# Norm correction terms pre-summed in bf16 before the ones-matmul, weight squares moved to the scalar engine, and one ring slot's block sums moved to the vector engine

A Trainium2 kernel in raw Bass for eight cores, reviewed for correctness before it was run.

## The reference

~~~python
import numpy as np
import jax
import jax.numpy as jnp
def _softmax(x, axis=-1):
    return jax.nn.softmax(x, axis=axis)
def _gelu(x):
    return jax.nn.gelu(x, approximate=True)
def _silu(x):
    return jax.nn.silu(x)
def _sigmoid(x):
    return jax.nn.sigmoid(x)
def _layernorm(x, axis=-1, eps=1e-5):
    m = jnp.mean(x, axis=axis, keepdims=True)
    v = jnp.var(x, axis=axis, keepdims=True)
    return (x - m) / jnp.sqrt(v + eps)
def _scatter_add(tgt, idx, src, axis=0):
    return tgt.at[idx].add(src)
def _segment_sum(src, seg, n):
    return jax.ops.segment_sum(src, seg, n)
kernel_name = 'mk_seq_postln_d1_jaxref_1024_9d717e'
def setup_inputs(seed: int = 0):
    np.random.seed(seed)
    _w = jnp.asarray
    def _L0_attn_setup():
        import jax, jax.numpy as jnp
        import numpy as np
        import math
        NUM_RFS = 1024
        DIM = 1024
        OUT_DIM = 1024
        B, S = (4, 2048)
        def _rfs(xw, ab, AB, gs):
            dot_products = jnp.einsum('...d,rd->...r', xw, ab[:, None] * gs)
            correction = (0.5 * jnp.sum(xw * xw, axis=-1))[..., None] * (ab * ab)
            return 1.0 / math.sqrt(NUM_RFS) * AB * jnp.exp(dot_products - correction)
        key = jax.random.key(seed)
        k1, k2, k3, k4 = jax.random.split(key, 4)
        x = jax.random.normal(k1, (B, S, DIM), dtype=jnp.float32) * 0.03
        input_weights = jax.random.normal(k2, (OUT_DIM, DIM), dtype=jnp.float32) * 0.03
        xis = jax.random.uniform(k3, (NUM_RFS,), dtype=jnp.float32) * 0.5
        proj_matrix = jax.random.normal(k4, (NUM_RFS, DIM), dtype=jnp.float32)
        return {'x': x, 'input_weights': input_weights, 'xis': xis, 'proj_matrix': proj_matrix}
    _L0_attn_in = _L0_attn_setup()
    def _L0_ffn_setup():
        import jax, jax.numpy as jnp
        import numpy as np
        DIM = 1024
        HIDDEN = 3072
        SCALE = 1.0 / 127.0
        def _dequant(w_int, dtype):
            return w_int.astype(dtype) * jnp.asarray(SCALE, dtype)
        key = jax.random.key(seed)
        k_x, k_g, k_u, k_d = jax.random.split(key, 4)
        x = jax.random.normal(k_x, (4, 2048, DIM), dtype=jnp.float32)
        w_gate = jax.random.randint(k_g, (HIDDEN, DIM), -127, 128, dtype=jnp.int32)
        w_up = jax.random.randint(k_u, (HIDDEN, DIM), -127, 128, dtype=jnp.int32)
        w_down = jax.random.randint(k_d, (DIM, HIDDEN), -127, 128, dtype=jnp.int32)
        return {'x': x, 'w_gate': w_gate, 'w_up': w_up, 'w_down': w_down}
    _L0_ffn_in = _L0_ffn_setup()
    _d = {
        "L0_attn_x": _L0_attn_in["x"],
        "L0_attn_input_weights": _L0_attn_in["input_weights"],
        "L0_attn_xis": _L0_attn_in["xis"],
        "L0_attn_proj_matrix": _L0_attn_in["proj_matrix"],
        "L0_ffn_w_gate": _L0_ffn_in["w_gate"],
        "L0_ffn_w_up": _L0_ffn_in["w_up"],
        "L0_ffn_w_down": _L0_ffn_in["w_down"],
    }
    _x0 = _d["L0_attn_x"]
    _d["L0_attn_x"] = jax.random.normal(jax.random.fold_in(jax.random.key(seed), 1), (2, 8192, 1024), dtype=_x0.dtype)
    del _x0
    return _d
def reference(L0_attn_x, L0_attn_input_weights, L0_attn_xis, L0_attn_proj_matrix, L0_ffn_w_gate, L0_ffn_w_up, L0_ffn_w_down):
    def _L0_attn_ref(x, input_weights, xis, proj_matrix):
        import jax, jax.numpy as jnp
        import numpy as np
        import math
        NUM_RFS = 1024
        DIM = 1024
        OUT_DIM = 1024
        B, S = (4, 2048)
        def _rfs(xw, ab, AB, gs):
            dot_products = jnp.einsum('...d,rd->...r', xw, ab[:, None] * gs)
            correction = (0.5 * jnp.sum(xw * xw, axis=-1))[..., None] * (ab * ab)
            return 1.0 / math.sqrt(NUM_RFS) * AB * jnp.exp(dot_products - correction)
        ab = xis
        AB = jnp.exp(xis)
        weights = _rfs(input_weights, ab, AB, proj_matrix)
        feats = _rfs(x, ab, AB, proj_matrix)
        return jnp.einsum('bsr,or->bso', feats, weights)
    def _L0_ffn_ref(x, w_gate, w_up, w_down):
        import jax, jax.numpy as jnp
        import numpy as np
        DIM = 1024
        HIDDEN = 3072
        SCALE = 1.0 / 127.0
        def _dequant(w_int, dtype):
            return w_int.astype(dtype) * jnp.asarray(SCALE, dtype)
        wg = _dequant(w_gate, x.dtype)
        wu = _dequant(w_up, x.dtype)
        wd = _dequant(w_down, x.dtype)
        gate = jnp.einsum('bsd,hd->bsh', x, wg)
        up = jnp.einsum('bsd,hd->bsh', x, wu)
        h = jax.nn.silu(gate) * up
        return jnp.einsum('bsh,dh->bsd', h, wd)
    x = L0_attn_x
    x = _layernorm(x + _L0_attn_ref(x, L0_attn_input_weights, L0_attn_xis, L0_attn_proj_matrix), axis=-1)
    x = _layernorm(x + _L0_ffn_ref(x, L0_ffn_w_gate, L0_ffn_w_up, L0_ffn_w_down), axis=-1)
    return x
~~~

## The kernel before

This version passed the check below.

~~~python
import math
import numpy as np
import ml_dtypes
import concourse.bass as bass
import concourse.mybir as mybir
from concourse.bass_utils import run_bass_kernel_spmd
F32 = mybir.dt.float32
BF16 = mybir.dt.bfloat16
I8 = mybir.dt.int8
AF = mybir.ActivationFunctionType
OP = mybir.AluOpType
NCORES = 8
D = 1024
H = 3072
T = 2048
TILE = 512
NT = T // TILE
NM = T // 128
DK = D // 128
RC = D // 128
HC = H // 128
HP = HC // 2
LN32 = math.log(32.0)
KB = 1024
SLOT = 7 * 1024
A_BLOCK = {1: 4, 2: 5, 3: 0, 4: 1, 5: 6, 6: 3, 7: 2}
B_BLOCK = {1: 4, 2: 0, 3: 2, 4: 3, 5: 1, 6: 6, 7: 5}
SBUF0 = 16512
ENGINES = ("sync", "gpsimd", "vector", "scalar", "tensor")
class Prog:
    def __init__(self, nc):
        self.nc = nc
        self.q = {e: [] for e in ENGINES}
        self.sem = {}
        self.count = {}
        self.waited = {}
    def counter(self, name):
        if name not in self.sem:
            self.sem[name] = self.nc.alloc_semaphore(name)
            self.count[name] = 0
        return self.sem[name]
    def wait(self, eng, *tokens):
        for tok in tokens:
            if tok is None:
                continue
            name, val = tok
            if self.waited.get((eng, name), 0) >= val:
                continue
            self.waited[eng, name] = val
            self.q[eng].append(lambda e, h=self.sem[name], v=val: e.wait_ge(h, v))
    def run(self, eng, fn, *tokens):
        self.wait(eng, *tokens)
        self.q[eng].append(fn)
    def mark(self, eng, fn, *tokens, by=1, name=None):
        self.wait(eng, *tokens)
        name = name or "s_" + eng
        h = self.counter(name)
        self.count[name] += by
        self.q[eng].append(lambda e: fn(e).then_inc(h, by))
        return name, self.count[name]
    def dma(self, eng, name, dst, src, *tokens):
        return self.mark(eng, lambda e: e.dma_start(dst, src), *tokens, by=16, name=name)
def build_nc():
    nc = bass.Bass("TRN2", target_bir_lowering=False)
    xfm_h = nc.dram_tensor("xfm", [128, NT * 4096], F32, kind="ExternalInput")
    xtok_h = nc.dram_tensor("xtok", [T, D], F32, kind="ExternalInput")
    projT_h = nc.dram_tensor("projT", [128, 8192], F32, kind="ExternalInput")
    iwT_h = nc.dram_tensor("iwT", [128, 8192], F32, kind="ExternalInput")
    wgu_h = nc.dram_tensor("wgu", [128, HC * 2048], I8, kind="ExternalInput")
    wd_h = nc.dram_tensor("wd", [128, HC * 1024], I8, kind="ExternalInput")
    t_hbm = nc.dram_tensor("t_hbm", [128, 7, 6144], BF16, kind="Internal")
    x1_hbm = nc.dram_tensor("x1_hbm", [T, D], BF16, kind="Internal")
    xisc_h = nc.dram_tensor("xisc", [128, DK], F32, kind="ExternalInput")
    out_h = nc.dram_tensor("out", [T, D], F32, kind="ExternalOutput")
    p = Prog(nc)
    def at(name, kb, cols, dt):
        return nc.alloc_sbuf_tensor_at(name, [128, cols], dt, offset=SBUF0 + int(kb * KB))
    ident = at("ident", 0, 128, BF16)
    identsrc = at("identsrc", 0.25, 128, BF16)
    mhalf = at("mhalf", 0.5, 128, BF16)
    xisc = at("xisc_sb", 1, DK, F32)
    biasx = at("biasx", 1.0625, DK, F32)
    lnst = at("lnst", 1.125, 8 * 8, F32)
    lnst2 = at("lnst2", 1.375, 8 * 16, F32)
    proj = at("proj", 2, 8192, BF16)
    iw = at("iw", 18, 8192, BF16)
    xf = at("xf", 34, NT * 4096, BF16)
    wt = at("wt", 66, 8192, BF16)
    fe = at("fe", 82, NT * 4096, BF16)
    xtok = at("xtok_sb", 114, 4 * 1024, F32)
    sqw = at("sqw", 114, 8192, BF16)
    z1 = at("z1", 130, 3 * 1024, F32)
    sqx = at("sqx", 130, 2 * 4096, BF16)
    swbc = at("swbc", 146, 1024, F32)
    sbc = at("sbc", 150, 2 * 512, F32)
    arg = at("arg", 182, 2 * 1024, F32)
    junk = at("junk", 205, 1024, BF16)
    x1k = at("x1k", 58, 4 * 1024, BF16)
    x1t = at("x1t", 2, NT * 4096, BF16)
    xsum = at("xsum", 34, 2 * 3 * 2048, BF16)
    hact = at("hact", 58, HC * 2048, BF16)
    zh = at("zh", 58, HC * 1024, F32)
    ring = at("ring", 154, 2 * SLOT, BF16)
    ebuf = at("ebuf", 182, 4 * 512, F32)
    wbuf = at("wbuf", 190, 4 * 512, F32)
    stage = [at(f"stage{i}", kb, 7 * 512, BF16) for i, kb in enumerate((198, 190))]
    zd = at("zd", 2, 8 * 1024, F32)
    tbuf = [at(f"tbuf{i}", kb, 6144, BF16) for i, kb in enumerate((154, 34, 178))]
    sbuf = [at(f"sbuf{i}", kb, 6144, BF16) for i, kb in enumerate((46, 166))]
    xres = at("xres", 190, 8 * 1024, BF16)
    junk2 = at("junk2", 206, 512, BF16)
    P = nc.alloc_psum_tensor("P", [128, 8 * 512], F32)
    def bank(b, n=1):
        return P[:, b * 512:(b + n) * 512]
    freed = {b: None for b in range(8)}
    t_xis = p.dma("sync", "ld_xis", xisc[:, :], xisc_h[:, :])
    t_src = p.mark("vector", lambda e: e.memset(identsrc[:, :], 1.0))
    t_half = p.mark("vector", lambda e: e.memset(mhalf[:, :], -0.5))
    t_bias = p.mark("vector", lambda e: e.tensor_scalar_add(biasx[:, :], xisc[:, :], -LN32), t_xis)
    def load(name, dst, src, *tokens):
        return p.dma("gpsimd", name, dst, src, *tokens)
    ld_x, ld_pj, ld_iw = {}, {}, {}
    def load_x(t, k):
        o = t * 4096 + k * 1024
        ld_x[t, k] = load(f"ld_x{t}{k}", xf[:, o:o + 1024], xfm_h[:, o:o + 1024])
    def load_pj(g, k):
        o = g * 4096 + k * 1024
        ld_pj[g, k] = load(f"ld_pj{g}{k}", proj[:, o:o + 1024], projT_h[:, o:o + 1024])
    for k in range(4):
        load_x(0, k)
        load_pj(0, k)
    t_ident = p.mark("gpsimd", lambda e: e.affine_select(
        ident[:, :], identsrc[:, :], [[-1, 128]], OP.is_equal, 0.0, base=0, channel_multiplier=1), t_src)
    for k in range(4):
        load_pj(1, k)
    def sums(view, toks, plan):
        out = {0: toks, 1: toks}
        for o, eng in zip((6, 4, 5, 3, 2), plan):
            one_sum(out, o, view, toks, eng)
        return out
    def one_sum(out, o, view, toks, eng):
        i, j, op = {6: (0, 2, OP.add), 4: (0, 1, OP.add), 5: (3, 1, OP.add),
                    3: (3, 0, OP.subtract), 2: (2, 1, OP.subtract)}[o]
        behind = {3: out.get(5), 2: out.get(6)}.get(o, ())
        d, a, b = view(o), view(i), view(j)
        n = a.shape[-1]
        step = 512 if eng == "gpsimd" else n
        for c in range(0, n, step):
            out[o] = (p.mark(eng, lambda e, c=c: e.tensor_tensor(
                d[:, c:c + step], a[:, c:c + step], b[:, c:c + step], op), *toks, *behind),)
    def slot_block(s, i, lo=0, hi=1024):
        return ring[:, s * SLOT + i * 1024 + lo:s * SLOT + i * 1024 + hi]
    ld_stage, st_stage, stage_done = {}, {}, {}
    def stage_buf(s):
        return s % 2 if s < 4 else 0
    def stage_load(s):
        b = stage_buf(s)
        free = st_stage.get(s - 2 if s < 5 else s - 1)
        ld_stage[s] = load(f"ld_stage{b}", stage[b][:, 0:2048], wd_h[:, s * 2048:(s + 1) * 2048], free)
    def stage_sums(s):
        b = stage[stage_buf(s)]
        done = sums(lambda i: b[:, i * 512:(i + 1) * 512], (ld_stage[s],), ["gpsimd"] * 5)
        stage_done[s] = [done[o][0] for o in (6, 4, 5, 3, 2)]
    def stage_store(s):
        b = stage_buf(s)
        st_stage[s] = p.dma("gpsimd" if s < 4 else "sync", f"st_stage{s if s < 4 else 4}", t_hbm[:, :, s * 512:(s + 1) * 512],
                            stage[b][:, :].rearrange("p (k n) -> p k n", k=7), *stage_done[s])
    for t in (1, 2, 3):
        for k in range(4):
            load_x(t, k)
    for k in range(4):
        ld_iw[k] = load(f"ld_iw{k}", iw[:, k * 2048:(k + 1) * 2048], iwT_h[:, k * 2048:(k + 1) * 2048])
    for s in range(2):
        stage_load(s)
    ORDER = list(range(1, HP)) + [0]
    ld_ring, w_sum = {}, {}
    def load_ring(n, *tokens):
        s = n % 2
        ld_ring[n] = load(f"ld_ring{s}", ring[:, s * SLOT:s * SLOT + 4096],
                          wgu_h[:, ORDER[n] * 4096:(ORDER[n] + 1) * 4096], *tokens)
    def ring_sums(n, w):
        w_sum[n, w] = sums(lambda i: slot_block(n % 2, i, w * 512, w * 512 + 512), (ld_ring[n],), ["gpsimd"] * 5)
    for n in range(2):
        load_ring(n)
    ld_xt = {}
    z1_read = {}
    def load_xt(i):
        s = i % 4
        first = (ld_iw[3], sw_mm[0]) if i < 4 else ()
        ld_xt[i] = p.dma("sync", f"ld_xt{s}", xtok[:, s * 1024:(s + 1) * 1024],
                         xtok_h[i * 128:(i + 1) * 128, :], *first, z1_read.get(i - 4))
    s_ready, sbc_used = {}, {}
    sq_read = {}
    t_sq = {}
    def norm_x(t):
        o = (t % 2) * 4096
        for k in range(2):
            a, b = k * 2048, (k + 1) * 2048
            t_sq[t, k] = p.mark("vector", lambda e, a=a, b=b: e.tensor_tensor(
                sqx[:, o + a:o + b], xf[:, t * 4096 + a:t * 4096 + b], xf[:, t * 4096 + a:t * 4096 + b], OP.mult),
                ld_x[t, 2 * k], ld_x[t, 2 * k + 1], sq_read.get(t - 2))
    def norm_x_mm(t, b):
        o = (t % 2) * 4096
        for dk in range(DK):
            fn = lambda e, dk=dk: e.matmul(
                bank(b), mhalf[:, :], sqx[:, o + dk * 512:o + (dk + 1) * 512], start=(dk == 0), stop=(dk == DK - 1))
            if dk < DK - 1:
                p.run("tensor", fn, t_sq[t, dk // 4], t_half, freed[b])
            else:
                sq_read[t] = p.mark("tensor", fn)
        c = (t % 2) * 512
        s_ready[t] = p.mark("scalar", lambda e: e.activation(
            sbc[:, c:c + 512], bank(b), AF.Copy), sq_read[t], sbc_used.get(t - 2))
        freed[b] = s_ready[t]
    def norm_w(k):
        a, b = k * 2048, (k + 1) * 2048
        t_sq["w", k] = p.mark("vector", lambda e: e.tensor_tensor(
            sqw[:, a:b], iw[:, a:b], iw[:, a:b], OP.mult), ld_iw[k])
    unit = [0]
    arg_used = {}
    arg_n = [0]
    t_exp = {}
    def evict_exp(ps, sb, t_s, rc, width, out, t_mm):
        s = arg_n[0] % 2
        arg_n[0] += 1
        a = arg[:, s * 1024:s * 1024 + width]
        t_arg = p.mark("vector", lambda e: e.scalar_tensor_tensor(
            a, sb, xisc[:, rc:rc + 1], ps, OP.mult, OP.add), t_mm, t_s, t_xis, arg_used.get(s))
        t_out = p.mark("scalar", lambda e: e.activation(
            out, a, AF.Exp, bias=biasx[:, rc:rc + 1], scale=xisc[:, rc:rc + 1]), t_arg, t_bias)
        arg_used[s] = t_out
        return t_arg, t_out
    def feat_mm(rc, dk, t, b, g):
        lhsT = proj[:, g * 4096 + dk * 512 + (rc % 4) * 128:g * 4096 + dk * 512 + (rc % 4) * 128 + 128]
        rhs = xf[:, t * 4096 + dk * 512:t * 4096 + (dk + 1) * 512]
        fn = lambda e: e.matmul(bank(b), lhsT, rhs, start=(dk == 0), stop=(dk == DK - 1))
        w = (ld_x[t, dk // 2], ld_pj[g, dk // 2], freed[b] if dk == 0 else None)
        if dk == DK - 1:
            return p.mark("tensor", fn, *w)
        p.run("tensor", fn, *w)
        return None
    def feat_unit(t, g, mid=None):
        b0 = 4 * (unit[0] % 2)
        unit[0] += 1
        toks = {}
        for dk in range(DK):
            if dk == 6 and mid is not None:
                mid((b0 + 7) % 8)
            for j in range(4):
                toks[j] = feat_mm(4 * g + j, dk, t, b0 + j, g)
        return b0, toks
    def feat_evict(t, g, b0, toks):
        for j in range(4):
            rc = 4 * g + j
            o = (t % 2) * 512
            freed[b0 + j], t_exp[t, rc] = evict_exp(
                bank(b0 + j), sbc[:, o:o + 512], s_ready[t], rc, 512,
                fe[:, t * 4096 + rc * 512:t * 4096 + (rc + 1) * 512], toks[j])
            sbc_used[t] = freed[b0 + j]
    t_wexp = {}
    def w_mm(rc, dk, oh, b):
        lhsT = proj[:, (rc // 4) * 4096 + dk * 512 + (rc % 4) * 128:(rc // 4) * 4096 + dk * 512 + (rc % 4) * 128 + 128]
        rhs = iw[:, dk * 1024 + oh * 512:dk * 1024 + (oh + 1) * 512]
        fn = lambda e: e.matmul(bank(b), lhsT, rhs, start=(dk == 0), stop=(dk == DK - 1))
        w = (ld_iw[dk // 2], freed[b] if dk == 0 else None)
        if dk == DK - 1:
            return p.mark("tensor", fn, *w)
        p.run("tensor", fn, *w)
        return None
    def w_unit(n, mid=None):
        b0 = 4 * (unit[0] % 2)
        unit[0] += 1
        toks = {}
        for dk in range(DK):
            for j in range(2):
                for oh in range(2):
                    toks[j] = w_mm(2 * n + j, dk, oh, b0 + 2 * j + oh)
        if mid is not None:
            mid((b0 + 4) % 8 + 2)
        return b0, toks
    sw_ready = [None]
    def w_evict(n, b0, toks):
        for j in range(2):
            rc = 2 * n + j
            t_arg, t_wexp[rc] = evict_exp(bank(b0 + 2 * j, 2), swbc[:, :], sw_ready[0], rc, 1024,
                                          wt[:, rc * 1024:(rc + 1) * 1024], toks[j])
            freed[b0 + 2 * j] = freed[b0 + 2 * j + 1] = t_arg
    sw_mm = [None]
    def norm_w_mm(b):
        for dk in range(DK):
            for h in range(2):
                fn = lambda e, dk=dk, h=h: e.matmul(
                    bank(b + h), mhalf[:, :], sqw[:, dk * 1024 + h * 512:dk * 1024 + (h + 1) * 512],
                    start=(dk == 0), stop=(dk == DK - 1))
                if dk < DK - 1 or h == 0:
                    p.run("tensor", fn, t_sq["w", dk // 2], freed[b + h])
                else:
                    sw_mm[0] = p.mark("tensor", fn)
        sw_ready[0] = p.mark("scalar", lambda e: e.activation(swbc[:, :], bank(b, 2), AF.Copy), sw_mm[0])
        freed[b] = freed[b + 1] = sw_ready[0]
    norm_x(0)
    u = feat_unit(0, 0)
    norm_x_mm(0, 7)
    feat_evict(0, 0, *u)
    norm_x(1)
    u = feat_unit(0, 1)
    feat_evict(0, 1, *u)
    u = feat_unit(1, 0, mid=lambda b: norm_x_mm(1, b))
    norm_x(2)
    feat_evict(1, 0, *u)
    u = feat_unit(1, 1)
    norm_x(3)
    feat_evict(1, 1, *u)
    u = feat_unit(2, 0, mid=lambda b: norm_x_mm(2, b))
    feat_evict(2, 0, *u)
    norm_w(0)
    norm_w(1)
    u = feat_unit(2, 1)
    feat_evict(2, 1, *u)
    norm_w(2)
    norm_w(3)
    u = feat_unit(3, 0, mid=lambda b: norm_x_mm(3, b))
    feat_evict(3, 0, *u)
    for n in range(4):
        u = w_unit(n, mid=norm_w_mm if n == 0 else None)
        if n == 0:
            for i in range(4):
                load_xt(i)
        w_evict(n, *u)
    for s in range(2):
        stage_sums(s)
        stage_store(s)
    for n in range(2):
        for w in range(2):
            ring_sums(n, w)
        stage_load(n + 2)
    for s in range(2, 4):
        stage_sums(s)
        stage_store(s)
    u = feat_unit(3, 1)
    feat_evict(3, 1, *u)
    t_mm1 = ("s_tensor", p.count["s_tensor"])
    ln_done = {}
    def ln_stats(n, z, t_z):
        c = 8 * (n % 8)
        col = lambda j: lnst[:, c + j:c + j + 1]
        t_m = p.mark("vector", lambda e: e.tensor_scalar_mul(col(1), col(0), -1.0 / D), t_z)
        t_m2 = p.mark("vector", lambda e: e.scalar_tensor_tensor(
            col(2), col(1), -1.0, col(1), OP.mult, OP.mult), t_m)
        t_v = p.mark("vector", lambda e: e.tensor_scalar_add(col(3), col(2), 1e-5), t_m2)
        def root():
            t_s = p.mark("scalar", lambda e: e.activation(junk[:, :], z, AF.Square, accum_out=col(4)), t_z)
            t_l = p.mark("scalar", lambda e: e.activation(
                col(5), col(4), AF.Ln, bias=col(3), scale=1.0 / D), t_v, t_s)
            return p.mark("scalar", lambda e: e.activation(col(6), col(5), AF.Exp, scale=-0.5), t_l)
        return col(1), col(6), root
    def attn_mm(i, oh, rc, b):
        t, m = divmod(i, 4)
        lhsT = fe[:, t * 4096 + rc * 512 + m * 128:t * 4096 + rc * 512 + (m + 1) * 128]
        rhs = wt[:, rc * 1024 + oh * 512:rc * 1024 + (oh + 1) * 512]
        fn = lambda e: e.matmul(bank(b), lhsT, rhs, start=(rc == 0), stop=(rc == RC - 1))
        w = (t_exp[t, rc], t_wexp[rc], freed[b] if rc == 0 else None)
        if rc == RC - 1 and oh == 1:
            return p.mark("tensor", fn, *w)
        p.run("tensor", fn, *w)
        return None
    ln1 = {}
    def attn(i, between=None, later=None):
        b0 = 2 * ((i + 2) % 3)
        for rc in range(RC):
            for oh in range(2):
                tok = attn_mm(i, oh, rc, b0 + oh)
        s = i % 3
        z = z1[:, s * 1024:(s + 1) * 1024]
        xt = xtok[:, (i % 4) * 1024:(i % 4 + 1) * 1024]
        c = 8 * (i % 8)
        t_z = p.mark("vector", lambda e: e.scalar_tensor_tensor(
            z, bank(b0, 2), 1.0, xt, OP.mult, OP.add, accum_out=lnst[:, c:c + 1]),
            tok, ld_xt[i], ln1.get(i - 3))
        freed[b0] = freed[b0 + 1] = t_z
        z1_read[i] = t_z
        if i + 4 < NM:
            load_xt(i + 4)
        negm, rstd, root = ln_stats(i, z, t_z)
        t_r = []
        def apply():
            o = (i % 4) * 1024
            ln1[i] = p.mark("vector", lambda e: e.tensor_scalar(
                x1k[:, o:o + 1024], z, negm, rstd, OP.add, OP.mult),
                t_r[0], t_mm1, turned.get(i - 4), st_x1.get(i - 4))
            st_x1[i] = p.dma("sync", f"st_x1{i % 4}", x1_hbm[i * 128:(i + 1) * 128, :], x1k[:, o:o + 1024], ln1[i])
        if later is not None:
            later.extend([lambda: t_r.append(root()), apply])
            return
        t_r.append(root())
        if between is not None:
            between()
        apply()
    t_x1t, turned, st_x1 = {}, {}, {}
    def turn(i, b):
        t, m = divmod(i, 4)
        pt = bank(b).bitcast(BF16)
        for dk in range(DK):
            fn = lambda e, dk=dk: e.transpose(
                pt[:, dk * 128:(dk + 1) * 128], x1k[:, (i % 4) * 1024 + dk * 128:(i % 4) * 1024 + (dk + 1) * 128], ident[:, :])
            if dk == DK - 1:
                tok = p.mark("tensor", fn)
            else:
                p.run("tensor", fn, ln1[i], t_ident, freed[b] if dk == 0 else None)
        turned[i] = tok
        dst = x1t[:, t * 4096:(t + 1) * 4096].rearrange("p (dk n) -> p dk n", dk=DK)[:, :, m * 128:(m + 1) * 128]
        src = pt.rearrange("p (dk n) -> p dk n", dk=DK)
        t_x1t[i] = freed[b] = p.mark("scalar", lambda e: e.activation(dst, src, AF.Copy), tok, t_mm1)
    x_op = {}
    def x_block(pr, i):
        if i < 4:
            row, col = ((0, 0), (1, 1), (0, 1), (1, 0))[i]
            o = (2 * pr + col) * 4096 + row * 2048
            return x1t[:, o:o + 2048]
        o = (pr * 3 + i - 4) * 2048
        return xsum[:, o:o + 2048]
    def x_sum(pr, o, eng="vector"):
        toks = tuple(t_x1t[i] for i in range(8 * pr, 8 * pr + 8)) + (t_mm1,)
        out = x_op.setdefault(pr, {0: toks, 1: toks})
        one_sum(out, o, lambda i: x_block(pr, i), toks, eng)
    last_norm = []
    x_todo = [5, 3, 4, 6, 2]
    def x_sum_next():
        x_sum(0, x_todo.pop(0))
    for i in range(NM):
        attn(i, x_sum_next if 10 <= i < 15 else None, last_norm if i == NM - 1 else None)
        if i >= 2:
            turn(i - 2, 6 + i % 2)
    t_h = {}
    eb_free, wb_free = {}, {}
    unit_pe = {}
    def hslot(s, half, tile):
        o = s * 4096 + half * 2048 + tile * 512
        return hact[:, o:o + 512]
    def product(k, n, pr, w, b, start, stop, *tokens):
        i, j = A_BLOCK[k], B_BLOCK[k]
        for dk in range(4):
            lhsT = slot_block(n % 2, i, w * 512 + dk * 128, w * 512 + (dk + 1) * 128)
            rhs = x_block(pr, j)[:, dk * 512:(dk + 1) * 512]
            fn = lambda e, dk=dk, lhsT=lhsT, rhs=rhs: e.matmul(
                bank(b), lhsT, rhs, start=(start and dk == 0), stop=(stop and dk == 3),
                skip_group_check=not start)
            if dk == 3:
                return p.mark("tensor", fn)
            p.run("tensor", fn, *w_sum[n, w][i], *x_op[pr][j], *tokens)
    def gate_up(u, n, pr, w, behind_copy=None, behind_three=None):
        s = ORDER[n]
        bB, bC, bA, bZ = range(4 * w, 4 * w + 4)
        sc = 1.0 if w == 0 else 1.0 / 16129.0
        par = w * 2 + u % 2
        eb = ebuf[:, par * 512:(par + 1) * 512]
        wb = wbuf[:, par * 512:(par + 1) * 512]
        t4 = product(4, n, pr, w, bB, True, True, freed[bB])
        c4 = p.mark("scalar", lambda e: e.activation(eb, bank(bB), AF.Copy, scale=sc), t4, eb_free.get(par))
        if behind_copy is not None:
            behind_copy()
        t5 = product(5, n, pr, w, bC, True, True, freed[bC])
        e1 = p.mark("vector", lambda e: e.scalar_tensor_tensor(eb, bank(bC), -sc, eb, OP.mult, OP.add), t5, c4)
        t1 = product(1, n, pr, w, bA, True, True, freed[bA])
        e2 = p.mark("vector", lambda e: e.scalar_tensor_tensor(eb, bank(bA), sc, eb, OP.mult, OP.add), t1, e1)
        t6 = product(6, n, pr, w, bZ, True, True, freed[bZ])
        w1 = p.mark("vector", lambda e: e.scalar_tensor_tensor(
            wb, bank(bZ), sc, eb, OP.mult, OP.add), t6, e2, wb_free.get(par), st_stage[3])
        freed[bZ] = w1
        if behind_three is not None:
            behind_three()
        t2 = product(2, n, pr, w, bB, False, True, c4)
        t3 = product(3, n, pr, w, bC, False, True, e1)
        t7 = product(7, n, pr, w, bA, True, True, e2)
        unit_pe[u] = t7
        h = {(i, j): hslot(s, i, 2 * pr + j) for i in range(2) for j in range(2)}
        late = (ln1[NM - 1],) + (tuple(st_x1[i] for i in range(NM - 4, NM)) + (turned[NM - 1],) if s == 0 else ())
        if w == 0:
            def silu(i, j, src, *tokens):
                return p.mark("scalar", lambda e: e.activation(h[i, j], src, AF.Silu, scale=1.0 / 127.0), *tokens)
            g21 = silu(1, 0, bank(bB), t2, *late)
            w2 = p.mark("vector", lambda e: e.scalar_tensor_tensor(wb, bank(bC), sc, wb, OP.mult, OP.add), t3, w1)
            g12 = silu(0, 1, bank(bC), t3, w2)
            w3 = p.mark("vector", lambda e: e.scalar_tensor_tensor(
                wb, bank(bB), -sc, wb, OP.mult, OP.add), t2, g21, w2)
            e3 = p.mark("vector", lambda e: e.scalar_tensor_tensor(eb, bank(bA), sc, eb, OP.mult, OP.add), t7, w1)
            wb_free[par] = silu(1, 1, wb, w3)
            eb_free[par] = silu(0, 0, eb, e3)
            freed[bB], freed[bC], freed[bA] = w3, g12, e3
            t_h[u] = eb_free[par]
            return
        sg = t_h[u]
        def mult(i, j, b, *tokens):
            return p.mark("vector", lambda e: e.scalar_tensor_tensor(
                h[i, j], bank(b), sc, h[i, j], OP.mult, OP.mult), sg, *tokens)
        h21 = mult(1, 0, bB, t2)
        w2 = p.mark("vector", lambda e: e.scalar_tensor_tensor(wb, bank(bC), sc, wb, OP.mult, OP.add), t3, w1)
        w3 = p.mark("vector", lambda e: e.scalar_tensor_tensor(wb, bank(bB), -sc, wb, OP.mult, OP.add), t2, w2)
        h12 = mult(0, 1, bC, t3)
        e3 = p.mark("vector", lambda e: e.scalar_tensor_tensor(eb, bank(bA), sc, eb, OP.mult, OP.add), t7, w1)
        wb_free[par] = p.mark("gpsimd", lambda e: e.tensor_tensor(h[1, 1], wb, h[1, 1], OP.mult), w3, sg)
        eb_free[par] = p.mark("gpsimd", lambda e: e.tensor_tensor(h[0, 0], eb, h[0, 0], OP.mult), e3, sg)
        freed[bB], freed[bC], freed[bA] = w3, h12, e3
        t_h[u] = (e3, eb_free[par])
    units = [(0, 0), (1, 0), (0, 1), (1, 1)] + [(n, pr) for n in range(2, HP) for pr in range(2)]
    for u, (n, pr) in enumerate(units):
        gate_up(u, n, pr, 0, *(last_norm if u == 0 else ()))
        if u == 0:
            turn(NM - 2, 6)
        if u == 1:
            x_sum(1, 3)
            x_sum(1, 4)
        gate_up(u, n, pr, 1)
        if u == 0:
            turn(NM - 1, 3)
            x_sum(1, 5)
            x_sum(1, 6, "gpsimd")
            x_sum(1, 2, "gpsimd")
        if pr == 1:
            s = n + 2 if 2 <= n < 10 else None
            if n + 2 < HP:
                load_ring(n + 2, unit_pe[u])
            if s is not None:
                stage_sums(s)
                stage_store(s)
            if n + 2 < HP:
                for w in range(2):
                    ring_sums(n + 2, w)
            if 1 <= n < 9:
                stage_load(n + 3)
    SEQ = (4, 5, 1, 3, 7, 2, 6)
    last = len(units) - 1
    ld_t, t_pe = {}, {}
    def load_t(i):
        b = i % 3
        first = {0: (unit_pe[last - 2],), 1: (unit_pe[last - 1],),
                 2: (unit_pe[last], *t_h[last])}.get(i, ())
        ld_t[i] = p.dma("sync", f"ld_t{b}", tbuf[b][:, :], t_hbm[:, B_BLOCK[SEQ[i % 7]], :],
                        *first, t_pe.get(i - 3), *st_stage.values())
    ld_xr = {}
    xr_done = {}
    def xr(row, m):
        o = ((1 - row) * 4096 if row else 0) + m * 1024
        o = row * 4096 + m * 1024
        return xres[:, o:o + 1024]
    def load_xr(pr, row, m):
        i = 8 * pr + 4 * row + m
        behind = (st_stage[11],) if row else (unit_pe[last], *t_h[last])
        ld_xr[pr, row, m] = p.dma("sync", f"ld_xr{row}{m}", xr(row, m), x1_hbm[i * 128:(i + 1) * 128, :],
                                  st_x1[i], *(behind if pr == 0 else (xr_done[0, m],)))
    for m in range(4):
        load_xr(0, 1, m)
    load_t(0)
    load_t(1)
    for m in range(4):
        load_xr(0, 0, m)
    load_t(2)
    s_op = {}
    s_used = {}
    def h_block(pr, i):
        row, col = ((0, 0), (1, 1), (0, 1), (1, 0))[i]
        return hact[:, :].rearrange("p (s h t n) -> p s h t n", s=HP, h=2, t=4)[:, :, col, 2 * pr + row, :]
    def s_sum(pr, o):
        i, j, op = {6: (0, 2, OP.add), 4: (0, 1, OP.add), 5: (3, 1, OP.add),
                    3: (3, 0, OP.subtract), 2: (2, 1, OP.subtract)}[o]
        if o < 4:
            dst = h_block(pr, o)
            behind = s_op[pr, {3: 5, 2: 6}[o]]
        else:
            b = o % 2 if o != 4 else 1
            b = {6: 0, 4: 1, 5: 0}[o]
            dst = sbuf[b][:, :].rearrange("p (s n) -> p s n", s=HP)
            behind = s_used.get(b) or unit_pe[last]
        a, c = h_block(pr, i), h_block(pr, j)
        s_op[pr, o] = p.mark("vector", lambda e: e.tensor_tensor(dst, a, c, op), behind, *h_done[pr])
    h_done = {0: t_h[last - 1], 1: t_h[last]}
    def s_view(pr, o):
        if o < 4:
            return h_block(pr, o)
        return sbuf[{6: 0, 4: 1, 5: 0}[o]][:, :].rearrange("p (s n) -> p s n", s=HP)
    def zrow(pr, row, m):
        if pr == 0:
            o = m * 2048 + row * 1024
            return zd[:, o:o + 1024].rearrange("p (c n) -> p c n", c=2)
        seg = zh[:, :].rearrange("p (s g n) -> p s g n", s=HP, g=4)
        if row == 0:
            return seg[:, 4 + 2 * m:6 + 2 * m, 2, :]
        o = m * 2048 + 1024
        return zh[:, o:o + 2 * 1024 - 512].rearrange("p (c n) -> p c n", c=3)[:, 0:3:2, :]
    def zq(pr, row, col, m):
        return zrow(pr, row, m)[:, col, :]
    st_out = {}
    part = {}
    def lcol(row, m, j):
        c = 16 * (4 * row + m) + j
        return lnst2[:, c:c + 1]
    junk_used = [None]
    def square_half(pr, row, col, m, tok):
        junk_used[0] = p.mark("scalar", lambda e: e.activation(
            junk2[:, :], zq(pr, row, col, m), AF.Square, accum_out=lcol(row, m, 2 + col)), tok, junk_used[0])
        return junk_used[0]
    def norm_out(pr, row, m, t_a, t_early, early, late, *read):
        col = lambda j: lcol(row, m, j)
        t_e = p.mark("vector", lambda e: e.tensor_scalar(
            col(4), col(2 + early), 1.0 / D, 1e-5, OP.mult, OP.add), t_early)
        t_q = square_half(pr, row, late, m, t_a)
        t_m = p.mark("vector", lambda e: e.tensor_scalar(col(5), col(0), col(1), 1.0 / D, OP.add, OP.mult), t_a)
        t_n = p.mark("vector", lambda e: e.tensor_scalar(col(6), col(0), col(1), -1.0 / D, OP.add, OP.mult), t_a)
        t_v = p.mark("vector", lambda e: e.scalar_tensor_tensor(
            col(7), col(6), col(5), col(4), OP.mult, OP.add), t_n, t_e)
        t_l = p.mark("scalar", lambda e: e.activation(
            col(8), col(2 + late), AF.Ln, bias=col(7), scale=1.0 / D), t_v, t_q)
        t_r = p.mark("scalar", lambda e: e.activation(col(9), col(8), AF.Exp, scale=-0.5), t_l)
        z = zrow(pr, row, m)
        t_o = p.mark("vector", lambda e: e.tensor_scalar(z, z, col(6), col(9), OP.add, OP.mult), t_r, *read)
        i = 8 * pr + 4 * row + m
        st_out[pr, row, m] = p.dma("sync", f"st{row}{m}", out_h[i * 128:(i + 1) * 128, :].rearrange("p (c n) -> p c n", c=2), z, t_o)
    def add(out, b, sc, other, acc, *tokens):
        if acc is None:
            return p.mark("vector", lambda e: e.scalar_tensor_tensor(
                out, bank(b), sc, other, OP.mult, OP.add), *tokens)
        return p.mark("vector", lambda e: e.scalar_tensor_tensor(
            out, bank(b), sc, other, OP.mult, OP.add, accum_out=acc), *tokens)
    def pool(out, a, c, op, *tokens):
        return p.mark("gpsimd", lambda e: e.tensor_tensor(out, a, c, op), *tokens)
    zt = {}
    def down_evict(pr, k, m, b, tok):
        z11, z12, z21, z22 = [zq(pr, i, j, m) for i in range(2) for j in range(2)]
        x0, x1 = xr(0, m), xr(1, m)
        if k == 4:
            left = (t_pe[4], s_op[0, 5]) if pr else ()
            zt[m] = {21: add(z21, b, 1.0, x1[:, 0:512], None, tok, ld_xr[pr, 1, m], *left)}
            freed[b] = zt[m][21]
            return
        q = zt[m]
        if k == 5:
            q[12] = add(z12, b, 1.0, x0[:, 512:1024], None, tok, ld_xr[pr, 0, m])
            q[11] = add(z11, b, -1.0, z21, None, q[21])
            freed[b] = q[11]
            q[22] = pool(z22, x1[:, 512:1024], x0[:, 512:1024], OP.subtract, ld_xr[pr, 0, m], ld_xr[pr, 1, m],
                         t_pe[6] if pr else None)
        elif k == 1:
            q[11] = freed[b] = add(z11, b, 1.0, z11, None, tok, q[11])
            q[22] = pool(z22, z22, z11, OP.add, q[22], q[11])
            t = pool(z11, z11, x0[:, 0:512], OP.add, q[22])
            q[11] = xr_done[pr, m] = pool(z11, z11, x1[:, 0:512], OP.subtract, t)
        elif k == 3:
            q[12] = freed[b] = add(z12, b, 1.0, z12, lcol(0, m, 1), tok, q[12])
            q["q12"] = square_half(pr, 0, 1, m, q[12])
            q[22] = pool(z22, z22, z12, OP.add, q[22], q[12])
        elif k == 7:
            q[11] = freed[b] = add(z11, b, 1.0, z11, lcol(0, m, 0), tok, q[11])
            norm_out(pr, 0, m, q[11], q["q12"], 1, 0, q[22])
        elif k == 2:
            q[21] = freed[b] = add(z21, b, 1.0, z21, lcol(1, m, 0), tok, q[21])
            q["q21"] = square_half(pr, 1, 0, m, q[21])
            q[22] = pool(z22, z22, z21, OP.subtract, q[22], q[21])
        else:
            q[22] = freed[b] = add(z22, b, 1.0, z22, lcol(1, m, 1), tok, q[22])
            norm_out(pr, 1, m, q[22], q["q21"], 0, 1)
    def down(i):
        pr, k = i // 7, SEQ[i % 7]
        o = A_BLOCK[k]
        ready = s_op[pr, o] if o > 1 else None
        view = s_view(pr, o)
        t_b = tbuf[i % 3]
        for m in range(4):
            b = (4 * i + m) % 8
            for s in range(HP):
                lhsT = view[:, s, m * 128:(m + 1) * 128]
                rhs = t_b[:, s * 512:(s + 1) * 512]
                fn = lambda e, lhsT=lhsT, rhs=rhs, s=s, b=b: e.matmul(
                    bank(b), lhsT, rhs, start=(s == 0), stop=(s == HP - 1))
                if s == HP - 1:
                    tok = p.mark("tensor", fn)
                elif s == 0:
                    p.run("tensor", fn, ld_t[i], ready, *h_done[pr], freed[b])
                else:
                    p.run("tensor", fn)
            if m == 3:
                t_pe[i] = tok
                if i + 3 < 14:
                    load_t(i + 3)
            down_evict(pr, k, m, b, tok)
        if o in (6, 4, 5):
            s_used[{6: 0, 4: 1, 5: 0}[o]] = tok
    s_sum(0, 6)
    for i in range(14):
        pr, k = i // 7, SEQ[i % 7]
        down(i)
        if k == 4:
            s_sum(pr, 4)
        elif k == 5:
            s_sum(pr, 2)
        elif k == 1:
            s_sum(pr, 5)
        elif k == 3:
            s_sum(pr, 3)
            if pr == 0:
                for m in range(4):
                    load_xr(1, 1, m)
                    load_xr(1, 0, m)
        elif k == 2 and pr == 0:
            s_sum(1, 6)
    p.wait("sync", *st_out.values())
    with nc.Block() as block:
        @block.sync
        def _(e):
            for f in p.q["sync"]:
                f(e)
        @block.gpsimd
        def _(e):
            for f in p.q["gpsimd"]:
                f(e)
        @block.vector
        def _(e):
            for f in p.q["vector"]:
                f(e)
        @block.scalar
        def _(e):
            for f in p.q["scalar"]:
                f(e)
        @block.tensor
        def _(e):
            for f in p.q["tensor"]:
                f(e)
    return nc
_NC_CACHE = None
def _get_nc():
    global _NC_CACHE
    if _NC_CACHE is None:
        _NC_CACHE = build_nc()
    return _NC_CACHE
def kernel(L0_attn_x, L0_attn_input_weights, L0_attn_xis, L0_attn_proj_matrix,
           L0_ffn_w_gate, L0_ffn_w_up, L0_ffn_w_down):
    x = np.asarray(L0_attn_x, dtype=np.float32)
    iw = np.asarray(L0_attn_input_weights, dtype=np.float32)
    xis = np.asarray(L0_attn_xis, dtype=np.float32)
    proj = np.asarray(L0_attn_proj_matrix, dtype=np.float32)
    wg = np.asarray(L0_ffn_w_gate, dtype=np.int32)
    wu = np.asarray(L0_ffn_w_up, dtype=np.int32)
    wd = np.asarray(L0_ffn_w_down, dtype=np.int32)
    def pack(mT, nchunk):
        f = mT.shape[1]
        return np.ascontiguousarray(
            mT.reshape(nchunk, 128, f).transpose(1, 0, 2).reshape(128, nchunk * f))
    xr = x.reshape(16384, D)
    xfmT = xr.T
    projT = np.ascontiguousarray(
        proj.T.reshape(DK, 128, 2, 512).transpose(1, 2, 0, 3).reshape(128, 8192))
    iwT = pack(np.ascontiguousarray(iw.T), DK)
    quads = ((0, 0), (1, 1), (0, 1), (1, 0))
    gu = np.stack([wg.astype(np.int8), wu.astype(np.int8)]).reshape(2, 2, HP, 128, 2, 4, 128)
    gu = np.stack([gu[:, i, :, :, j] for i, j in quads])
    wgu = np.ascontiguousarray(gu.transpose(5, 2, 0, 1, 4, 3).reshape(128, HC * 2048))
    wdq = wd.T.astype(np.int8).reshape(2, HP, 128, 2, 512)
    wdq = np.stack([wdq[i, :, :, j] for i, j in quads])
    wdT = np.ascontiguousarray(wdq.transpose(2, 1, 0, 3).reshape(128, HC * 1024))
    xisc = np.ascontiguousarray(xis.reshape(DK, 128).T)
    in_maps = []
    for c in range(NCORES):
        xfc = xfmT[:, c * T:(c + 1) * T].reshape(DK, 128, NT, TILE)
        xfc = np.ascontiguousarray(
            xfc.transpose(1, 2, 0, 3).reshape(128, NT * 4096))
        in_maps.append(dict(
            xfm=xfc, xtok=np.ascontiguousarray(xr[c * T:(c + 1) * T]),
            projT=projT, iwT=iwT, wgu=wgu, wd=wdT, xisc=xisc))
    nc = _get_nc()
    res = run_bass_kernel_spmd(nc, in_maps, core_ids=list(range(NCORES)))
    out = np.concatenate([res.results[c]["out"] for c in range(NCORES)], axis=0)
    return out.reshape(2, 8192, D)
~~~

## The change

The `-0.5*sum(x^2)` corrections for `x` and for `input_weights` took 8 and 16 matmuls; the change folds the squared chunks together with vector adds first, leaving 2 matmuls per token tile and 4 for the weights. The weight squares are made by the scalar engine as a Square activation to relieve the vector engine. The weight-norm matmuls are issued at `dk == 6` of the first weight unit so that `swbc` is ready earlier. The sums of ring slot 1 go to the vector engine between weight units, shortening the gpsimd queue before gate/up.

~~~diff
--- before.py
+++ after.py
@@ -177,10 +177,10 @@
     def load_ring(n, *tokens):
         s = n % 2
         ld_ring[n] = load(f"ld_ring{s}", ring[:, s * SLOT:s * SLOT + 4096],
                           wgu_h[:, ORDER[n] * 4096:(ORDER[n] + 1) * 4096], *tokens)
-    def ring_sums(n, w):
-        w_sum[n, w] = sums(lambda i: slot_block(n % 2, i, w * 512, w * 512 + 512), (ld_ring[n],), ["gpsimd"] * 5)
+    def ring_sums(n, w, eng="gpsimd"):
+        w_sum[n, w] = sums(lambda i: slot_block(n % 2, i, w * 512, w * 512 + 512), (ld_ring[n],), [eng] * 5)
     for n in range(2):
         load_ring(n)
     ld_xt = {}
     z1_read = {}
@@ -193,30 +193,36 @@
     sq_read = {}
     t_sq = {}
     def norm_x(t):
         o = (t % 2) * 4096
+        half = []
         for k in range(2):
             a, b = k * 2048, (k + 1) * 2048
-            t_sq[t, k] = p.mark("vector", lambda e, a=a, b=b: e.tensor_tensor(
+            t_q = p.mark("vector", lambda e, a=a, b=b: e.tensor_tensor(
                 sqx[:, o + a:o + b], xf[:, t * 4096 + a:t * 4096 + b], xf[:, t * 4096 + a:t * 4096 + b], OP.mult),
                 ld_x[t, 2 * k], ld_x[t, 2 * k + 1], sq_read.get(t - 2))
+            half.append(p.mark("vector", lambda e, c=o + a: e.tensor_tensor(
+                sqx[:, c:c + 1024], sqx[:, c:c + 1024], sqx[:, c + 1024:c + 2048], OP.add), t_q))
+        t_sq[t] = p.mark("vector", lambda e: e.tensor_tensor(
+            sqx[:, o:o + 1024], sqx[:, o:o + 1024], sqx[:, o + 2048:o + 3072], OP.add), *half)
     def norm_x_mm(t, b):
         o = (t % 2) * 4096
-        for dk in range(DK):
-            fn = lambda e, dk=dk: e.matmul(
-                bank(b), mhalf[:, :], sqx[:, o + dk * 512:o + (dk + 1) * 512], start=(dk == 0), stop=(dk == DK - 1))
-            if dk < DK - 1:
-                p.run("tensor", fn, t_sq[t, dk // 4], t_half, freed[b])
-            else:
-                sq_read[t] = p.mark("tensor", fn)
+        p.run("tensor", lambda e: e.matmul(bank(b), mhalf[:, :], sqx[:, o:o + 512], start=True, stop=False),
+              t_sq[t], t_half, freed[b])
+        sq_read[t] = p.mark("tensor", lambda e: e.matmul(
+            bank(b), mhalf[:, :], sqx[:, o + 512:o + 1024], start=False, stop=True))
         c = (t % 2) * 512
         s_ready[t] = p.mark("scalar", lambda e: e.activation(
             sbc[:, c:c + 512], bank(b), AF.Copy), sq_read[t], sbc_used.get(t - 2))
         freed[b] = s_ready[t]
     def norm_w(k):
         a, b = k * 2048, (k + 1) * 2048
+        t_sq["w", k] = p.mark("scalar", lambda e: e.activation(sqw[:, a:b], iw[:, a:b], AF.Square), ld_iw[k])
+    def add_w(k, far):
+        c = k * 2048
+        toks = (t_sq["w", k], t_sq["w", k + 1] if far == 2048 else None)
         t_sq["w", k] = p.mark("vector", lambda e: e.tensor_tensor(
-            sqw[:, a:b], iw[:, a:b], iw[:, a:b], OP.mult), ld_iw[k])
+            sqw[:, c:c + 1024], sqw[:, c:c + 1024], sqw[:, c + far:c + far + 1024], OP.add), *toks)
     unit = [0]
     arg_used = {}
     arg_n = [0]
     t_exp = {}
@@ -271,13 +277,13 @@
         b0 = 4 * (unit[0] % 2)
         unit[0] += 1
         toks = {}
         for dk in range(DK):
+            if dk == 6 and mid is not None:
+                mid((b0 + 4) % 8 + 2)
             for j in range(2):
                 for oh in range(2):
                     toks[j] = w_mm(2 * n + j, dk, oh, b0 + 2 * j + oh)
-        if mid is not None:
-            mid((b0 + 4) % 8 + 2)
         return b0, toks
     sw_ready = [None]
     def w_evict(n, b0, toks):
         for j in range(2):
@@ -286,15 +292,14 @@
                                           wt[:, rc * 1024:(rc + 1) * 1024], toks[j])
             freed[b0 + 2 * j] = freed[b0 + 2 * j + 1] = t_arg
     sw_mm = [None]
     def norm_w_mm(b):
-        for dk in range(DK):
+        for k in (0, 2):
             for h in range(2):
-                fn = lambda e, dk=dk, h=h: e.matmul(
-                    bank(b + h), mhalf[:, :], sqw[:, dk * 1024 + h * 512:dk * 1024 + (h + 1) * 512],
-                    start=(dk == 0), stop=(dk == DK - 1))
-                if dk < DK - 1 or h == 0:
-                    p.run("tensor", fn, t_sq["w", dk // 2], freed[b + h])
+                fn = lambda e, c=k * 2048 + h * 512, h=h, k=k: e.matmul(
+                    bank(b + h), mhalf[:, :], sqw[:, c:c + 512], start=(k == 0), stop=(k == 2))
+                if k == 0 or h == 0:
+                    p.run("tensor", fn, t_sq["w", k], freed[b + h])
                 else:
                     sw_mm[0] = p.mark("tensor", fn)
         sw_ready[0] = p.mark("scalar", lambda e: e.activation(swbc[:, :], bank(b, 2), AF.Copy), sw_mm[0])
         freed[b] = freed[b + 1] = sw_ready[0]
@@ -310,30 +315,39 @@
     feat_evict(1, 0, *u)
     u = feat_unit(1, 1)
     norm_x(3)
     feat_evict(1, 1, *u)
+    norm_w(0)
     u = feat_unit(2, 0, mid=lambda b: norm_x_mm(2, b))
     feat_evict(2, 0, *u)
-    norm_w(0)
     norm_w(1)
+    add_w(0, 1024)
     u = feat_unit(2, 1)
     feat_evict(2, 1, *u)
     norm_w(2)
     norm_w(3)
+    add_w(1, 1024)
+    add_w(0, 2048)
     u = feat_unit(3, 0, mid=lambda b: norm_x_mm(3, b))
     feat_evict(3, 0, *u)
+    for w in (2, 3):
+        add_w(w, 1024)
+    add_w(2, 2048)
     for n in range(4):
         u = w_unit(n, mid=norm_w_mm if n == 0 else None)
         if n == 0:
             for i in range(4):
                 load_xt(i)
         w_evict(n, *u)
+        if n in (1, 2):
+            ring_sums(1, n - 1, "vector")
     for s in range(2):
         stage_sums(s)
         stage_store(s)
     for n in range(2):
-        for w in range(2):
-            ring_sums(n, w)
+        if n == 0:
+            for w in range(2):
+                ring_sums(0, w)
         stage_load(n + 2)
     for s in range(2, 4):
         stage_sums(s)
         stage_store(s)
~~~

## The check

The check is the build for the chip, then a run in the instruction-level simulator with its race detector on. The run must end, and the outputs must be finite and agree with the reference within bounds. The ways it can end:

A. it passes
B. a data race: two accesses to the same memory (SBUF, PSUM or DRAM) that nothing orders, a PSUM bank conflict among them
C. a semaphore race: a wait that different increments can meet, or an increment or clear that is not ordered with a wait and can change what the wait sees
D. deadlock or hang: instructions wait on each other for ever, whether the build finds the cycle, the simulator stops, or the run times out
E. NaN or inf turns up in an output or on the way
F. wrong values: finite, but they differ from the reference by more than the check allows
G. a read of memory that was never written or still holds another tile's data, or an access out of bounds
H. the build refuses the kernel: no space, an operand or instruction that the hardware rules do not allow, or a check of the builder such as low-precision accumulation
I. the chip stops the program with an error

## The review, before the run

**Pre-summed `sqx`.** One tile is eight chunks of 512 columns. Each half add folds columns 0–1023 and 1024–2047 of its half, giving dk0+dk2 and dk1+dk3, then dk4+dk6 and dk5+dk7. The last add takes `o + 2048:o + 3072`. So `o:o+512` holds the even chunks and `o+512:o+1024` the odd ones, and the two matmuls cover all eight.

The Trainium skill's VectorE page says the pipeline drain does not make a same-engine read-after-write safe. Here each add waits: `t_q` for the half adds, `*half` for the last. Tensor waits `t_sq[t]`. Rewriting the slot two tiles later waits `sq_read.get(t - 2)`, which follows every add. The lambdas bind `a`, `b` and `c` as defaults, and `o` is constant per call.

**`sqw` (114–130 KB, shared with `xtok`).** This hand-over deserves the least trust, because writers moved to another engine and the region is soon overwritten by DMA.
- Scalar writes four 2048-column pieces, each after its `ld_iw[k]`.
- `add_w(k, 1024)` waits the scalar token, then replaces `t_sq["w", k]` with a vector token.
- `add_w(0, 2048)` comes after `add_w(1, 1024)` and waits both; `add_w(2, 2048)` likewise follows pieces 2 and 3.
- Columns 0–1023 end as dk0..3 and 4096–5119 as dk4..7. `norm_w_mm` reads `k*2048 + h*512` for k = 0 and 2, with start on 0 and stop on 2.
- The marked matmul (k=2, h=1) adds no wait, but h=0 just before it waited for `t_sq["w", 2]`.
- `load_xt` waits `sw_mm[0]`. Through tensor, that follows both final adds, hence all four scalar writes and all six vector adds.

**`iw` read by scalar.** `x1t` later covers 18–34 KB. Its writer is scalar and waits `t_mm1`, which follows `norm_w_mm` and so the Square reads.

**PSUM.** Seven feature units precede `w_unit(0)`, so `b0 = 4` and the callback gets bank 2. Banks 2 and 3 belonged to `feat_unit(3, 0)`, and `freed[b + h]` holds its eviction tokens. The open groups are in banks 4–7. The skill's PSUM page limits a start flag's clearing to its own 2 KiB bank, so those partial sums survive. `w_unit(1)` uses banks 0–3, and at dk 0 it waits the scalar copy stored in `freed[2]` and `freed[3]`. Bank 7, used by `norm_x_mm(3)`, is likewise guarded.

**Ring slot 1.** `ring_sums(1, n - 1, "vector")` runs for n = 1 and 2, giving w = 0 and 1 once each; of the first two fills gpsimd keeps only slot 0. Each op waits `ld_ring[1]`. Overwriting blocks 3 and 2 waits the tokens of 5 and 6 through `behind`. Tensor waits `w_sum[n, w][i]`, and `A_BLOCK` touches all seven blocks, so the reload `load_ring(3, unit_pe[u])` follows every vector access. The `ld_ring1` wait at 16 also precedes the next increment. Blocks 0 and 1 are never rewritten by the sums. Integer sums reach at most 254, exact in bf16.

**Deadlock and counts.** Every wait uses a token marked earlier in emission order, and each queue runs in that order, so no cycle can form. Slot 1's load sits in the gpsimd queue before any wait on late compute. Counts come from `Prog.count`, so the extra marks shift no literal value. `sw_ready[0]` and `sw_mm[0]` are set inside `w_unit(0)`, before `w_evict` and `load_xt` use them.

**Operand rules.** The adds are bf16 SBUF elementwise ops at partition 0, with output exactly equal to the first input. Square is already used in `ln_stats`. All bytes read have been written.

**Numerics.** The x norm is near 1024. Rounding 512 pair sums near 2 and 256 four-term sums near 4 to bf16 adds an error of about 0.1 to the total, or 0.05 after the half. Multiplied by `xis`² ≤ 0.25 this is at most about 0.013 in the exponent, and only for features already near exp(-128). The features that matter have `xis` near 0.1 or less, where it is about 5e-4. Weight norms are near 0.9, so their error is negligible.

Chances: A 92%, B 3%, C 1%, D 1%, E 0.5%, F 1.5%, G 0.5%, H 0.4%, I 0.1%.

Forecast: A

## The result

The version passed the check. It also gave the right result on a Trainium2 chip.

## Which parts matter

Each of these was run through the same check:

- the change without its part at lines 290 to 296 (from `for dk in range(DK):`) of the kernel before: passed the check

## Why

**What decides.** The version passed the check and was right on a Trainium2 chip. The explanation below is traced from the code. The one partial run bears only on the weight-norm matmuls.

**`sqx` folds.** In `norm_x`, each half add waits for its own square (`t_q`), and the last add waits for `*half`. The first of the two matmuls waits for `t_sq[t]`, and the second follows it in the tensor queue. Eight 512-column chunks become 512 columns of even chunks and 512 of odd ones, and `norm_x_mm` reads both. If the last add read from `o + 1024`, it would take in the unfolded chunks 2 and 3 and leave out chunks 4 to 7. That slip is not run.

**`sqw`, then `xtok`.** Scalar writes the squares, vector folds them, tensor reads them, and four DMAs then fill the same 16 KB. The order is a chain of tokens:
- `add_w(k, 1024)` waits for the scalar token.
- `add_w(0, 2048)` and `add_w(2, 2048)` each come last for their half of `sqw` and leave their tokens in `t_sq["w", 0]` and `t_sq["w", 2]`.
- `norm_w_mm` waits for both, and `load_xt` waits for `sw_mm[0]`.

If `add_w(k, 1024)` for pieces 1 and 3 came after the 2048 adds, unfolded data would be summed. That slip is not run.

**Banks at `dk == 6`.** Seven feature units come before `w_unit(0)`, so `b0` is 4 and `(b0 + 4) % 8 + 2` is 2. The callback uses banks 2 and 3 while groups are open in 4 to 7. It waits for `freed[b + h]`, and `w_unit(1)` later waits for the copy stored there. A callback on a bank of the open unit would restart a group still being summed. That slip is not run.

**Ring slot 1.** Vector runs `ring_sums(1, 0, "vector")` and `ring_sums(1, 1, "vector")`, while gpsimd keeps slot 0 of the first two fills and both slots of the later refills. Every product waits for `w_sum[n, w][i]`, and the reload waits for `unit_pe[u]`. Leaving slot 1 in the gpsimd loop too would fold blocks 2 and 3 twice, with two engines writing the same blocks. That slip is not run.

**What the partial run says.** Without the new loop in `norm_w_mm`, the old sixteen matmuls read all of `sqw` after it has been folded. With s0 to s7 as the chunk sums, they add up all eight once, plus s1 + s2 + 2·s3 + s5 + s6 + 2·s7. That is eight extra chunks, so a weight norm near 0.92 is about doubled. The tokens still order every access, and the run passed.

The reference makes this plausible. The extra exponent is about -0.46·`xis`², at most 0.115 in size at `xis` = 0.5. It is below 0.005 at `xis` ≤ 0.1, where most of the features that matter lie. That account is worked out on paper, not measured.

**Not settled.** The check's value comparison does not confirm the weight-norm arithmetic; here that rests on reading the indices. No run isolates the `sqx` rounding, the ring move or the callback's new place. Nothing above shows whether the version is faster.

## On a chip

The chip gave the right result, so no difference from the simulator showed in the run reported. The Trainium skill's VectorE page says consecutive vector instructions can read stale data on silicon without a semaphore; here the code puts a token between each square and its folds. Speed and behaviour over many runs are shown by nothing above.

## The review in hindsight

The forecast was right. The step it trusted least was the hand-over of `sqw`. The review followed the token that `add_w` replaces, noted that the unwaited last matmul is covered by the one before it, and tied `load_xt` to `sw_mm[0]`. The bank count at `dk == 6` and the reload of ring slot 1 were also worked out with real numbers, and they hold.

One gap remains in the numerics. "Weight norms are near 0.9, so their error is negligible" is about rounding, and the review stopped there. The same small factor, half the norm times `xis`², suggests that even a doubled norm hardly moves the output; the partial run shows that the check does not catch it. So agreement with the reference says little about whether the four weight matmuls cover each chunk once. The review's index count carries that claim, and it did make that count.

## What to carry to other kernels

When partial sums are folded in place before a matmul, count which chunks each remaining read covers, and change the folds and the matmul loop together. A passing comparison may not see a mistake there: here the old loop over folded data counted about twice the norm and still passed. Work out how strongly the term reaches the output before counting agreement as evidence for it. When a write moves to another engine, follow the replaced token through to the last reader and to the next use of the buffer.
